# A change to a kernel

A Trainium2 kernel in raw Bass. Each change is traced through the code before it is run; then its result is given, and at the end why.

## The inputs

From the reference program:

~~~python
kernel_name = 'mk_adaln_d1_jaxref_r4_9f3fa3'
~~~

The reference program's inputs, by name, type and shape:

~~~text
L0_attn_x: float32 [1, 4096, 256]
L0_attn_mem: float32 [64, 256]
L0_attn_wq: float32 [256, 256]
L0_attn_wk: float32 [256, 256]
L0_attn_wv: float32 [256, 256]
L0_attn_wo: float32 [256, 256]
L0_attn_w1: float32 [1024, 256]
L0_attn_b1: float32 [1024]
L0_attn_w2: float32 [256, 1024]
L0_attn_b2: float32 [256]
L0_attn_lin1: float32 [256, 256]
L0_attn_lin2: float32 [256, 256]
L0_attn_alpha: float32 []
L0_attn_theta: float32 []
L0_ffn_wg: float32 [64, 256]
L0_ffn_shared_w1: float32 [1536, 256]
L0_ffn_shared_w2: float32 [256, 768]
L0_ffn_expert_w1: float32 [64, 1536, 256]
L0_ffn_expert_w2: float32 [64, 256, 768]
L0_c: float32 [1, 256]
L0_wmod: float32 [256, 1536]
~~~

## The kernel

This version passes the check below. Parts that the changes do not touch are left out, as marked.

~~~python
import math
from contextlib import ExitStack
import concourse.bass as bass
from concourse import mybir
F32 = mybir.dt.float32
F32R = mybir.dt.float32r
BF16 = mybir.dt.bfloat16
I32 = mybir.dt.int32
U32 = mybir.dt.uint32
ALU = mybir.AluOpType
ACT = mybir.ActivationFunctionType
AX = mybir.AxisListType.X
P = 128
D = 256
DC = D // P
HID = 1024
HC = HID // P
# ... lines 18 to 20 left out
TOKENS = 4096
TILES = TOKENS // P
CH = 512
TPC = CH // P
CHUNKS = TOKENS // CH
# ... lines 26 to 28 left out
FFN = 768
FC = FFN // P
CAP = 160
CAP_B = CAP - P
HALF = CAP // 2
ROW = D + E + 1
# ... lines 35 to 39 left out
def wait_past(engine, sem, value):
    if isinstance(value, int) and value <= 0:
        return
    engine.wait_ge(sem, value)
# ... lines 44 to 46 left out
def flat(a):
    names = "abcd"[:len(a.shape) - 1]
    return a.rearrange(f"p {' '.join(names)} -> p ({' '.join(names)})")
def mm_split(nc, out, w, x, first, last):
    pairs = ((w[0], x[0]), (w[0], x[1]), (w[1], x[0]))
    for i, (a, b) in enumerate(pairs):
        ins = nc.tensor.matmul(out, a, b, start=first and i == 0, stop=last and i == 2, skip_group_check=True)
    return ins
# ... lines 55 to 66 left out
def inverse_sqrt(dve, done, calls, y, var, t):
# ... lines 68 to 76 left out
    for k, op in enumerate(ops):
        op().then_inc(done, 1)
        dve.wait_ge(done, calls * RSQRT_OPS + k + 1)
def shared_buffers(nc, ctx, inner):
    def sb(where, name, shape, dt=F32):
        return where.enter_context(nc.sbuf_tensor(name, shape, dt))
    return {
        "mod": sb(ctx, "mod", [P, 6, D]),
        "ident": sb(ctx, "ident", [P, P]),
        "early": sb(ctx, "early", [P, HC * CH]),
        "last_row": sb(ctx, "last_row", [P, TPC, ROW]),
        "last_index": sb(ctx, "last_index", [P, TPC, TOPK], U32),
        "w1T": [sb(inner, f"w1T_{part}", [P, DC, HID], F32R) for part in ("high", "low")],
        "w2T": [sb(inner, f"w2T_{part}", [P, HC, D], F32R) for part in ("high", "low")],
        "b1c": sb(inner, "b1c", [P, HC]),
        "b2c": sb(inner, "b2c", [P, DC]),
        "pair": [sb(inner, f"pair_{part}", [P, HC, P], F32R) for part in ("high", "low")],
# ... lines 94 to 96 left out
def cut(pair, *at):
    return tuple(t[at] for t in pair)
def memory_stage(nc, T, buf, psum, S):
    with ExitStack() as ctx:
        def sb(name, shape, dt=F32):
            return ctx.enter_context(nc.sbuf_tensor("a_" + name, shape, dt))
        def split(name, shape):
            return sb(name + "_high", shape, F32R), sb(name + "_low", shape, F32R)
        w1T, w2T, mod, ident, b1c, b2c = (buf[k] for k in ("w1T", "w2T", "mod", "ident", "b1c", "b2c"))
        wqk = sb("wqk", [P, 2, DC, D])
        wv = split("wv", [P, DC, D])
        woT = sb("woT", [P, DC, D])
        w2n = split("w2n", [P, DC, HID])
# ... lines 110 to 132 left out
        xms = [split(f"xm{q}", [P, D]) for q in range(4)]
        xT = sb("xT", [P, DC, P])
        xTs = split("xT", [P, DC, P])
        qT = split("qT", [P, DC, P])
        kT = split("kT", [P, DC, 2, P])
# ... lines 138 to 149 left out
        h = flat(buf["last_row"][:])[:, 0:HID]
        e_sum = flat(buf["last_row"][:])[:, HID:HID + D]
        gp = sb("gp", [P, HID])
        hT = buf["pair"]
        e = sb("e", [P, D])
        es = [split(f"e{p}", [P, D]) for p in range(2)]
        eT = split("eT", [P, DC, P])
        with ExitStack() as at_first:
            raw = [at_first.enter_context(nc.sbuf_tensor(f"a_raw{i}", [P, HID], F32))[:] for i in range(8)]
        dzs = [split(f"dz{p}", [P, HID]) for p in range(2)]
        hsp = [split(f"h{p}", [P, HID]) for p in range(2)]
        dz_raw, h_raw, w2T_raw = raw[2:4], raw[6:8], raw[4:6]
        wmod = [a.rearrange("p (k n) -> p k n", k=DC) for a in raw[0:3]]
# ... lines 163 to 165 left out
        x_pre = [a.rearrange("p (t d) -> p t d", t=TPC)
                 for a in (dz_raw[1], h_raw[0], h_raw[1], dz_sum[:], raw[1], dz_raw[1], dz_raw[0], dz_raw[1])]
        def bank(b, n=CH):
            return psum[b][:, 0:n]
# ... lines 170 to 172 left out
        def mm(out, lhsT, rhs, first, last):
            return nc.tensor.matmul(out, lhsT, rhs, start=first, stop=last, skip_group_check=True)
# ... lines 175 to 190 left out
        def _(sp):
# ... lines 192 to 201 left out
            sp.dma_start(wmod[0], T["wmod"][:, :, 0:CH]).then_inc(S("wmod_in0"), 16)
# ... lines 203 to 208 left out
            for j in (1, 2):
                sp.dma_start(wmod[j], T["wmod"][:, :, j * CH:(j + 1) * CH]).then_inc(S(f"wmod_in{j}"), 16)
# ... lines 211 to 231 left out
            def clear_slots(i):
                part = bass.ds(i * CLEARED, CLEARED)
                for half, rows in enumerate((P, CAP_B)):
# ... lines 235 to 248 left out
            for half, rows in enumerate((P, CAP_B)):
# ... lines 250 to 262 left out
            sp.dma_start(first_xT(buf).rearrange("p (t d) -> p t d", t=TPC),
                         T["xT"][0:CH, :].rearrange("(t p) d -> p t d", p=P)).then_inc(S("xT_first"), 16)
# ... lines 265 to 270 left out
        def _(pool):
# ... lines 272 to 306 left out
            def weight_low(i, name, raw, pair):
                pool.wait_ge(S("w_high"), i)
                pool.tensor_tensor(flat(pair[1][:]), flat(raw[:]), flat(pair[0][:]).bitcast(F32), ALU.subtract)\
# ... lines 310 to 351 left out
        def _(act):
            act.wait_ge(S("cond_in"), 16)
            act.activation(cond_s[:], cond[:], ACT.Sigmoid).then_inc(S("cond_s"), 1)
            def weight_high(name, raw, high):
                act.wait_ge(S(name), 16)
                act.copy(high, raw).then_inc(S("w_high"), 1)
            def turned(n):
# ... lines 359 to 361 left out
                act.copy(flat(xT[:]), bank(6, D)).then_inc(S("xT"), 1)
                wait_past(act, S("z_mm"), 2 * n)
                act.copy(flat(xTs[0][:]), bank(6, D)).then_inc(S("xT_high"), 1)
# ... lines 365 to 369 left out
            def error_high(m, pm):
                act.wait_ge(S("e"), m + 1)
                wait_past(act, S("dW_mm"), 4 * m - 4 - 4 * pm)
                act.copy(es[pm][0][:], e[:]).then_inc(S("e_high"), 1)
                act.wait_ge(S("eT_mm"), m + 1)
                wait_past(act, S("dh_mm"), 2 * m)
                act.copy(flat(eT[0][:]), bank(2, D)).then_inc(S("eT_high"), 1)
                wait_past(act, S("swaT_out"), (m - 1) * 16)
                act.copy(flat(swaT[:]), psum[2][:, D:2 * D]).then_inc(S("swaT"), 1)
            def dz_high(m, pm):
# ... lines 380 to 386 left out
                elif not known(m, 2):
                    act.wait_ge(S("stats"), CHUNKS)
                for g in range(2):
                    act.wait_ge(S("dz"), 2 * m + g + 1)
                    act.copy(dzs[pm][0][:, g * CH:(g + 1) * CH], dz[:, g * CH:(g + 1) * CH])\
# ... lines 392 to 394 left out
            def body(n, q, pairs):
# ... lines 396 to 400 left out
                act.copy(flat(qT[0][:]), bank(0, D))
                act.copy(kT[0][:, :, p, :], psum[0][:, D:2 * D].rearrange("p (c t) -> p c t", c=DC))\
# ... lines 403 to 407 left out
                if known(n, 1):
                    act.wait_ge(S("v_mm"), n + 1)
                    wait_past(act, S("o_mm"), n)
                    act.copy(v[:, p, :], bank(1, D)).then_inc(S("v"), 1)
# ... lines 412 to 414 left out
                act.copy(xms[q][0][:], xm[:]).then_inc(S("xm_high"), 1)
# ... lines 416 to 424 left out
                if not known(n, 1):
                    act.wait_ge(S("v_mm"), n + 1)
                    act.copy(v[:, p, :], bank(1, D)).then_inc(S("v"), 1)
# ... lines 428 to 440 left out
                act.copy(flat(probT[:, 2:4, :, :]), bank(2)).then_inc(S("probT_hi"), 1)
                for g in range(2):
                    act.wait_ge(S("hT_mm"), 2 * n + g + 1)
                    wait_past(act, S("pred_mm"), n)
                    act.copy(flat(hT[0][:, 4 * g:4 * g + 4, :]), bank(3 + g)).then_inc(S("hT_high"), 1)
# ... lines 446 to 453 left out
                elif not known(n, 2):
                    act.wait_ge(S("stats"), 3)
                act.copy(hsp[p][0][:], h[:]).then_inc(S("h_high"), 1)
# ... lines 457 to 461 left out
                elif not known(n, 2):
# ... lines 463 to 467 left out
                act.copy(swa[:], psum[7][:, D:2 * D]).then_inc(S("swa"), 1)
# ... lines 469 to 475 left out
            act.copy(flat(hT[0][:]), first_xT(buf)).then_inc(S("xT_first_high"), 1)
            dz_high(LAST, 0)
            for j in range(4):
                act.wait_ge(S("dW"), 4 * (LAST - 1) + j + 1)
                k, part = j // 2, slice((j % 2) * CH, (j % 2 + 1) * CH)
                act.copy(w1T[0][:, k, part], dW1T[:, k, part]).then_inc(S("w_high"), 1)
            for g in range(4):
                act.wait_ge(S("w2T_mm"), g + 1)
                act.copy(flat(w2T[0][:, 2 * g:2 * g + 2, :]), bank(W2T_AT[g])).then_inc(S("w_high"), 1)
            act.wait_ge(S("w_high"), 14)
        @block.vector
        def _(dve):
            def weight_low(i, raw, pair):
                dve.wait_ge(S("w_high"), i)
                dve.tensor_tensor(pair[1], raw, pair[0].bitcast(F32), ALU.subtract).then_inc(S("w_low"), 1)
# ... lines 491 to 509 left out
            def deviations(call, chunks):
                cols = slice(chunks[0] * TPC, (chunks[-1] + 1) * TPC)
                dve.wait_ge(S("moments"), chunks[-1] + 1)
                inverse_sqrt(dve, S("rstd"), call, rstd[:, cols], moments[:, cols, 1], half[:, cols])
                dve.scalar_tensor_tensor(out=offset[:, cols], in0=moments[:, cols, 0], scalar=-1.0, in1=rstd[:, cols],
# ... lines 515 to 537 left out
            def grad_z(m):
# ... lines 539 to 542 left out
                for g in range(2):
                    dve.wait_ge(S("dh_mm"), 2 * m + g + 1)
                    dve.tensor_tensor(dz[:, g * CH:(g + 1) * CH], bank((7, 0)[g]), gp[:, g * CH:(g + 1) * CH],
                                      ALU.mult).then_inc(S("dz"), 1)
            def grad_z_low(m, pm):
                for g in range(2):
                    dve.wait_ge(S("dz_high"), 2 * m + g + 1)
                    c = slice(g * CH, (g + 1) * CH)
                    dve.tensor_tensor(dzs[pm][1][:, c], dz[:, c], dzs[pm][0][:, c].bitcast(F32), ALU.subtract)\
                       .then_inc(S("dz_low"), 1)
            def gather_dW(b, into, banks, js=range(4)):
                for j in js:
                    part = into[:, j // 2, (j % 2) * CH:(j % 2 + 1) * CH]
                    dve.wait_ge(S("dW_mm"), 4 * b + j + 1)
                    wait_past(dve, S("dW"), 4 * b + j - 7)
                    dve.tensor_tensor(part, part, bank(banks[j]), ALU.add).then_inc(S("dW"), 1)
# ... lines 559 to 561 left out
            def body(n, q, pairs):
# ... lines 563 to 590 left out
                for g in range(2):
# ... lines 592 to 594 left out
                    dve.tensor_tensor(zb[:, g * CH:(g + 1) * CH], bank(5 + g), b1row[:, g * CH:(g + 1) * CH], ALU.add)\
# ... lines 596 to 598 left out
                elif known(n, 2) and not known(n, 3):
# ... lines 600 to 627 left out
                for g in range(2):
                    if first:
                        weight_low(4 + g, w2T_raw[g], (halves(w2T[0])[g], halves(w2T[1])[g]))
                    dve.wait_ge(S("hT_high"), 2 * n + g + 1)
                    wait_past(dve, S("pred_mm"), n)
                    dve.tensor_tensor(flat(hT[1][:, 4 * g:4 * g + 4, :]), bank(3 + g),
                                      flat(hT[0][:, 4 * g:4 * g + 4, :]).bitcast(F32), ALU.subtract)\
                       .then_inc(S("hT_low"), 1)
# ... lines 636 to 649 left out
                elif not known(n, 2):
                    statistics(5)
                elif known(n, 3) and not known(n, 4):
                    deviations(1, range(1, CHUNKS))
# ... lines 654 to 675 left out
            dve.tensor_tensor(flat(hT[1][:]), first_xT(buf), flat(hT[0][:]).bitcast(F32), ALU.subtract)\
# ... lines 677 to 679 left out
            def w1_low(j):
                k, part = j // 2, slice((j % 2) * CH, (j % 2 + 1) * CH)
# ... lines 682 to 689 left out
            for b, at in ((b1c, slice(0, HC)), (b2c, slice(HC, HC + DC))):
                dve.scalar_tensor_tensor(out=b[:], in0=b[:], scalar=keep[:, 0:1], in1=psum[3][:, at],
# ... lines 692 to 695 left out
        def _(pe):
            pe.wait_ge(S("ident"), 1)
            def modulations(js):
                pe.wait_ge(S("cond_w"), 1)
                for j in js:
                    pe.wait_ge(S(f"wmod_in{j}"), 16)
                    for k in range(DC):
                        ins = mm(bank(MOD_BANK[j]), cond_w[:, k, :], wmod[j][:, k, :], k == 0, k == DC - 1)
# ... lines 704 to 720 left out
            def backward(m):
# ... lines 722 to 724 left out
                for g in range(2):
                    for k in range(DC):
                        ins = mm_split(nc, bank((7, 0)[g]), cut(eT, slice(None), k, slice(None)),
                                       cut(w2n, slice(None), k, slice(g * CH, (g + 1) * CH)), k == 0, k == DC - 1)
                    ins.then_inc(S("dh_mm"), 1)
            def gradient_w2(b, tiles, banks):
                pe.wait_ge(S("e_low"), b + len(tiles))
                pe.wait_ge(S("h_low"), b + len(tiles))
                for j in range(4):
                    yield j
                    for t in tiles:
                        ins = mm_split(nc, bank(banks[j]),
                                       cut(es[t], slice(None), slice((j // 2) * P, (j // 2 + 1) * P)),
                                       cut(hsp[t], slice(None), slice((j % 2) * CH, (j % 2 + 1) * CH)),
                                       t == tiles[0], t == tiles[-1])
                    ins.then_inc(S("dW_mm"), 1)
            def gradient_w1(b, tiles, banks):
                pe.wait_ge(S("xm_low"), b - 1 + len(tiles))
                pe.wait_ge(S("dz_low"), 2 * (b - 1 + len(tiles)))
                for j in range(4):
                    yield j
                    for t, at in enumerate(tiles):
                        ins = mm_split(nc, bank(banks[j]),
                                       cut(xms[at], slice(None), slice((j // 2) * P, (j // 2 + 1) * P)),
                                       cut(dzs[t], slice(None), slice((j % 2) * CH, (j % 2 + 1) * CH)),
                                       t == 0, at == tiles[-1])
                    ins.then_inc(S("dW_mm"), 1)
            def gradient(n, q):
# ... lines 753 to 756 left out
                for j in part:
                    if j == 0:
                        pe.wait_ge(S("v"), n + 1)
                    elif j == 1:
# ... lines 761 to 763 left out
            def values(n):
# ... lines 765 to 768 left out
                for k in range(DC):
                    ins = mm_split(nc, bank(1, D), cut(xTs, slice(None), k, slice(None)),
                                   cut(wv, slice(None), k, slice(None)), k == 0, k == DC - 1)
                ins.then_inc(S("v_mm"), 1)
            def hidden_layer(n, g, ks):
                for k in ks:
                    ins = mm_split(nc, bank(5 + g), cut(xTs, slice(None), k, slice(None)),
                                   cut(w1T, slice(None), k, slice(g * CH, (g + 1) * CH)), k == 0, k == DC - 1)
                if ks[-1] == DC - 1:
                    ins.then_inc(S("z_mm"), 1)
            def body(n, q, pairs):
# ... lines 780 to 784 left out
                for j in range(4):
                    for k in range(DC):
                        ins = mm(psum[0][:, j * P:(j + 1) * P], wqk[:, j // 2, k, (j % 2) * P:(j % 2 + 1) * P],
# ... lines 788 to 798 left out
                for c in range(DC):
                    for i, (left, right) in enumerate(((0, 0), (0, 1), (1, 0))):
                        for b in range(2):
                            rows = slice(b * DH, (b + 1) * DH)
                            ins = mm(psum[3 + b][:, c * D:(c + 1) * D], qT[left][rows, c, :], kT[right][rows, c, :, :],
# ... lines 804 to 845 left out
                for c in range(DC):
                    for t in range(2):
                        for b in range(2):
                            hd = 2 * c + b
                            ins = mm(psum[5][b * DH:(b + 1) * DH, c * P:(c + 1) * P],
# ... lines 851 to 855 left out
                for k in range(HC):
                    if k % 4 == 0:
                        pe.wait_ge(S("hT_low"), 2 * n + k // 4 + 1)
                        if first:
                            pe.wait_ge(S("w_low"), 4 + k // 4)
                    ins = mm_split(nc, bank(7, D), cut(hT, slice(None), k, slice(None)),
                                   cut(w2T, slice(None), k, slice(None)), k == 0, k == HC - 1)
# ... lines 863 to 866 left out
                for k in range(DC):
                    ins = mm(psum[7][:, D:2 * D], oT[:, k, :], woT[:, k, :], k == 0, k == DC - 1)
# ... lines 869 to 871 left out
            def last_w1(at, t, first, last):
                for j in range(4):
                    ins = mm_split(nc, bank(3 + j),
                                   cut(xms[at], slice(None), slice((j // 2) * P, (j // 2 + 1) * P)),
                                   cut(dzs[t], slice(None), slice((j % 2) * CH, (j % 2 + 1) * CH)), first, last)
# ... lines 877 to 904 left out
            for g in range(4):
                for j in (2 * g, 2 * g + 1):
                    ins = mm_split(nc, psum[W2T_AT[g]][:, (j % 2) * D:(j % 2 + 1) * D],
                                   cut(hsp[0], slice(None), slice(j * P, (j + 1) * P)),
                                   cut(es[0], slice(None), slice(None)), False, j % 2 == 1)
# ... lines 910 to 913 left out
            for j in range(HC):
                mm(psum[3][:, j:j + 1], dz_sum[:, j * P:(j + 1) * P], ones[:, 0:1], True, True)
            for j in range(DC):
                ins = mm(psum[3][:, HC + j:HC + j + 1], e_sum[:, j * P:(j + 1) * P], ones[:, 0:1], True, True)
            ins.then_inc(S("db_mm"), 1)
def token_stage(nc, T, buf, psum, S):
    with ExitStack() as ctx:
        def sb(name, shape, dt=F32):
            return ctx.enter_context(nc.sbuf_tensor("b_" + name, shape, dt))
        def split(name, shape):
            return sb(name + "_high", shape, F32R), sb(name + "_low", shape, F32R)
# ... lines 925 to 932 stand in the diff
        token = sb("token", [P, TPC], I32)
        carry = sb("carry", [P, E])
        xT = sb("xT", [P, TPC, D])
        xTs = [t[:].rearrange("p j n -> p (j n)").rearrange("p (t d) -> p t d", t=TPC) for t in buf["pair"]]
        swaT = sb("swaT", [P, TPC, D])
        hidden = buf["early"][:].rearrange("p (j n) -> p j n", j=HC)
        h2 = split("h2", [P, HC, CH])
        om = sb("om", [P, TPC, D])
        g1 = sb("g1", [P, TPC, D])
        g2 = sb("g2", [P, TPC, D])
        x = sb("x", [P, TPC, D])
        x2 = sb("x2", [P, TPC, D])
        stats = sb("stats", [P, TPC, 6])
        moments = sb("moments", [P, TPC, 2])
        rstd = sb("rstd", [P, TPC])
# ... lines 948 to 954 stand in the diff
        gsum = sb("gsum", [P, TPC])
        grec = sb("grec", [P, TPC])
        top = sb("top", [P, TPC, TOPK])
        rest = sb("rest", [P, TPC, E])
        chosen = sb("chosen", [P, TPC, E])
        chosen_b = sb("chosen_b", [P, TPC, E], BF16)
        wsum = sb("wsum", [P, TPC])
# ... lines 962 to 967 left out
        row = sb("row", [P, TPC, ROW])
        def bank(b, n=CH):
            return psum[b][:, 0:n]
        def mm(out, lhsT, rhs, first, last):
            return nc.tensor.matmul(out, lhsT, rhs, start=first, stop=last, skip_group_check=True)
        def wide(a, n):
            return a.unsqueeze(2).to_broadcast([P, TPC, n])
        def rows_of(a):
            return a.unsqueeze(1).to_broadcast([P, TPC, D])
        def block_of(a, k):
# ... lines 978 to 992 stand in the diff
        swaT_tiles = T["swaT"].rearrange("(c t p) d -> p (c t) d", p=P, t=TPC)
        out_rows = T["out"][0:TOKENS, :].rearrange("(c t p) d -> p (c t) d", p=P, t=TPC)
        BANK_Z = range(8)
        BANK_FIRST = [3, 4, 5, 6] + W2T_AT
        BANK_SH = [2, 3, 4, 5, 6, 7, 0, 1, 2, 3, 4, 5]
        BANK_END = [2, 3, 4, 5, 0, 1, 6, 7, 2, 3, 4, 5]
        LIST = 16 * TPC * TOPK
        block = ctx.enter_context(nc.Block())
        @block.sync
        def _(sp):
# ... lines 1003 to 1006 left out
                sp.dma_start(xT[:], xT_tiles[:, tiles(c), :]).then_inc(S("xT_in"), 16)
            def load_swaT(c):
                wait_past(sp, S("parts"), c)
                sp.dma_start(swaT[:], swaT_tiles[:, tiles(c), :]).then_inc(S("swaT_in"), 16)
            def load(c):
                wait_past(sp, S("x2"), c)
                sp.dma_start(x[:], x_rows[:, tiles(c), :]).then_inc(S("x_in"), 16)
# ... lines 1014 to 1028 stand in the diff
            with sp.Fori(1, CHUNKS - 2) as c:
                load_xT(c + 2)
                load_swaT(c + 1)
                store(c)
                load(c + 1)
            load_swaT(CHUNKS - 1)
# ... lines 1035 to 1041 stand in the diff
            sp.wait_ge(S("level0"), 16 * TPC)
            sp.dma_start(first_rows(buf), slot_rows(T, 0)).then_inc(S("x_first"), 16)
            sp.wait_ge(S("base_out"), 16 * (CHUNKS - 1))
            sp.wait_ge(S("w1_first"), 16)
            sp.wait_ge(S("x_first"), 16)
        @block.gpsimd
        def _(pool):
            pool.memset(before[:], 1.0)
# ... lines 1050 to 1056 left out
            pool.iota(token[:], pattern=[[P, TPC]], base=0, channel_multiplier=1).then_inc(S("route_const"), 1)
            def tokens(c, row):
                if not isinstance(c, int) or c > 1:
                    wait_apart(pool, S("row_out"), (c - 1) * LIST, S("passed_pool"))
                pool.tensor_copy(row[:, :, D + E:ROW].bitcast(I32), token[:].unsqueeze(2)).then_inc(S("row_id"), 1)
                wait_apart(pool, S("row_id"), c, S("passed_pool"))
                pool.tensor_scalar(token[:], token[:], float(CH), None, ALU.add).then_inc(S("token"), 1)
                wait_apart(pool, S("token"), c, S("passed_pool"))
            def scatter(c, row, index, ks, done):
                wait_apart(pool, S("weight"), c, S("passed_pool"))
                wait_apart(pool, S("row_x"), c, S("passed_pool"))
# ... lines 1068 to 1074 stand in the diff
                tokens(c, row)
                scatter(c, row, index, range(TOPK), lambda k: S("row_out"))
            tokens(CHUNKS, buf["last_row"])
            scatter(CHUNKS, buf["last_row"], buf["last_index"], range(HELD), lambda k: S(f"level{k}"))
            pool.wait_ge(S("row_out"), (CHUNKS - 1) * LIST)
            for k in range(HELD):
                pool.wait_ge(S(f"level{k}"), 16 * TPC)
        @block.scalar
        def _(act):
            def late(c):
                for g in range(2):
# ... lines 1086 to 1109 stand in the diff
                act.copy(xTs[0][:], xT[:]).then_inc(S("xT_high"), 1)
            def body(c, after, more):
# ... lines 1112 to 1118 stand in the diff
                        act.wait_ge(S("h2"), c * HC + j)
                        wait_past(act, S("om_mm"), 2 * c)
# ... lines 1121 to 1130 stand in the diff
                    copy_rows(c, hm, row)
                for g, (dst, banks) in enumerate(((g1, (5, 6)), (g2, (7, 0)))):
                    for m in range(DC):
                        act.wait_ge(S("lin_mm"), c * 4 + 2 * g + m + 1)
                        wait_past(act, S("mT_mm"), 2 * c)
                        if g == 1:
                            wait_past(act, S("base_out"), (c - 1) * 16)
                        act.activation(block_of(dst, m), by_tile(bank(banks[m])), ACT.Sigmoid)\
                           .then_inc(S("gated"), 1)
# ... lines 1140 to 1148 stand in the diff
            body(CHUNKS - 1, True, False)
            late(CHUNKS)
            act.copy(buf["last_row"][:, :, 0:D], hm_last[:]).then_inc(S("row_x"), 1)
            late_shared(CHUNKS, BANK_END)
        @block.vector
        def _(dve):
            def clamps():
                dve.tensor_scalar(mod[:, 4, :], mod[:, 4, :], 1.0, None, ALU.add)
                clamp = hm
                for j, g in enumerate((2, 5)):
# ... lines 1159 to 1168 left out
            dve.wait_ge(S("route_const"), 1)
            def low(out, raw, high):
                return dve.tensor_tensor(out, raw, high.bitcast(F32), ALU.subtract)
            def x_low(c):
                dve.wait_ge(S("xT_high"), c)
                low(xTs[1][:], xT[:], xTs[0][:]).then_inc(S("xT_low"), 1)
            def h2_low(c):
                for g in range(4):
                    dve.wait_ge(S("h2_high"), c * HC + 2 * g + 2)
                    part = slice(2 * g, 2 * g + 2)
                    low(flat(h2[1][:, part, :]), flat(hidden[:, part, :]), flat(h2[0][:, part, :]))\
                        .then_inc(S("h2_low"), 1)
            def route(c, row):
                lp = bank(2, TPC * E).rearrange("p (t e) -> p t e", t=TPC)
                dve.wait_ge(S("gate_mm"), c)
# ... lines 1184 to 1191 stand in the diff
                dve.reciprocal(grec[:], gsum[:]).then_inc(S("grec"), 1)
                dve.wait_ge(S("grec"), c)
                dve.tensor_tensor(gate[:], gate[:], wide(grec[:], E), ALU.mult).then_inc(S("gate"), 1)
                wait_apart(dve, S("gate"), c, S("passed_dve"))
                for t in range(TPC):
                    ins = dve.max(top[:, t, :], gate[:, t, :])
                ins.then_inc(S("top"), 1)
                wait_apart(dve, S("top"), c, S("passed_dve"))
# ... lines 1200 to 1210 left out
                if row is not buf["last_row"]:
                    wait_past(dve, S("row_out"), (c - 1) * LIST)
                dve.tensor_tensor(row[:, :, D:D + E], gate[:], wide(wrec[:], E), ALU.mult).then_inc(S("weight"), 1)
# ... lines 1214 to 1233 left out
                if index is not buf["last_index"]:
                    wait_past(dve, S("row_out"), (c - 1) * LIST)
                dve.tensor_scalar(index[:], slot8[:], -1.0, float(E * CAP), ALU.mult, ALU.add).then_inc(S("index"), 1)
            def merge(c):
                dve.wait_ge(S("gated"), 4 * c + 2)
                dve.tensor_tensor(g1[:], g1[:], swaT[:], ALU.mult)
                dve.wait_ge(S("gated"), 4 * c + 4)
# ... lines 1241 to 1249 stand in the diff
                    dve.wait_ge(S("sh_mm"), (c - 1) * 2 * FC + 2 * j + 2)
# ... lines 1251 to 1259 stand in the diff
                    dve.wait_ge(S("so_mm"), 2 * c - 1 + g)
                    if not isinstance(c, int) or c < CHUNKS:
                        wait_past(dve, S("base_out"), (c - 1) * 16)
                    dve.tensor_tensor(base[:, 2 * g:2 * g + 2, :], bank(6 + g).rearrange("p (t d) -> p t d", t=2),
                                      mod[:, 5, :].unsqueeze(1).to_broadcast([P, 2, D]), ALU.mult)\
                       .then_inc(S("base_raw"), 1)
                    dve.wait_ge(S("base_raw"), 2 * c - 1 + g)
# ... lines 1267 to 1300 left out
            def body(c, after, more):
                h2_low(c)
                if after:
                    route(c, row)
                for m in range(DC):
                    dve.wait_ge(S("om_mm"), 2 * c + m + 1)
                    wait_past(dve, S("parts"), c)
                    dve.tensor_scalar(block_of(om, m), by_tile(bank(3 + m)), b2c[:, m:m + 1], None, ALU.add)\
                       .then_inc(S("om"), 1)
                if after:
# ... lines 1311 to 1324 stand in the diff
                    if after:
                        base_rows(c, c + 1, x2)
                    residual(c, x2, hm, False)
                else:
                    residual(c, x2_last, hm_last, True)
                    shared(c, BANK_SH)
            for g in range(4):
                low(flat(w2T[1][:, 2 * g:2 * g + 2, :]), bank(W2T_AT[g]), flat(w2T[0][:, 2 * g:2 * g + 2, :]))\
# ... lines 1333 to 1336 left out
            with dve.Fori(2, CHUNKS - 1) as c:
                body(c, True, True)
            body(CHUNKS - 1, True, False)
            route(CHUNKS, buf["last_row"])
            base_rows(CHUNKS - 1, CHUNKS, x2)
            slots_of(CHUNKS, buf["last_index"])
            shared(CHUNKS, BANK_END)
            base_rows(CHUNKS, CHUNKS, x2_last, last_base(buf))
        @block.tensor
        def _(pe):
# ... lines 1347 to 1355 left out
            def gates(c):
                pe.wait_ge(S("hT"), 2 * c)
                for t in range(TPC):
                    for k in range(DC):
                        ins = mm(psum[2][:, t * E:(t + 1) * E], hT[:, k, t * P:(t + 1) * P], wgT[:, k, :],
                                 k == 0, k == DC - 1)
                ins.then_inc(S("gate_mm"), 1)
            def ranks(c):
                pe.wait_ge(S("chosen"), c)
                flat = chosen_b[:].rearrange("p t e -> p (t e)")
                mm(psum[1][:, 0:TPC * E], every[:], flat, True, True)
                mm(psum[1][:, D:D + TPC * E], before[:], flat, True, True).then_inc(S("rank_mm"), 1)
            def shared_up(c, banks, step):
                for i in range(2 * FC):
                    j, part = i // 2, i % 2
                    step(i)
                    if i >= 8:
# ... lines 1373 to 1394 stand in the diff
                if i == 1:
                    pe.wait_ge(S("om"), 2 * c + 2)
                if i in (3, 4, 5, 6):
                    pe.wait_ge(S("gated"), 4 * c + i - 2)
                if i == 7:
                    pe.wait_ge(S("carry"), c * TPC)
            def after_merge(c, i):
# ... lines 1402 to 1411 left out
            def gate_of_attention(c, m):
                for k in range(DC):
                    ins = mm(bank(5 + m), linT[:, 0, k, m * P:(m + 1) * P], block_of(swaT, k), k == 0, k == DC - 1)
                ins.then_inc(S("lin_mm"), 1)
            def body(c, after, last=False):
                if after:
                    pe.wait_ge(S("xT_low"), c)
                for j in range(HC):
                    if not after and j >= 4:
# ... lines 1421 to 1423 left out
                    if j == 6 and after:
                        wait_past(pe, S("base_raw"), 2 * c - 2)
                    for k in range(DC):
                        ins = mm_split(nc, bank((BANK_Z if after else BANK_FIRST)[j]), cut(w1T, slice(None), k, slice(j * P, (j + 1) * P)),
                                       [block_of(a, k) for a in xTs], k == 0, k == DC - 1)
                    ins.then_inc(S("z_mm"), 1)
                if not after:
                    pe.wait_ge(S("lin_in"), 16)
                pe.wait_ge(S("swaT_in"), 16 * (c + 1))
                pe.wait_ge(S("h2"), c * HC + 6)
                gate_of_attention(c, 0)
                if after:
                    turn_rows(c, hm)
                pe.wait_ge(S("h2"), c * HC + 7)
                gate_of_attention(c, 1)
                if after:
                    gates(c)
                pe.wait_ge(S("h2"), c * HC + 5)
                for m in range(DC):
                    for k in range(HC):
                        if m == 0 and k % 2 == 0:
                            pe.wait_ge(S("h2_low"), c * 4 + k // 2 + 1)
                        ins = mm_split(nc, bank(3 + m), cut(w2T, slice(None), k, slice(m * P, (m + 1) * P)),
                                       cut(h2, slice(None), k, slice(None)), k == 0, k == HC - 1)
                    ins.then_inc(S("om_mm"), 1)
                if after:
                    ranks(c)
                for k in range(DC):
                    pe.wait_ge(S("om"), 2 * c + k + 1)
                    for m in range(DC):
                        ins = mm(bank((7, 0)[m]), linT[:, 1, k, m * P:(m + 1) * P], block_of(om, k), k == 0, k == DC - 1)
                        if k == DC - 1:
                            ins.then_inc(S("lin_mm"), 1)
                if after and not last:
                    shared_up(c, BANK_SH, lambda i: amid(c, i))
                    shared_down(c)
                if last:
                    pe.wait_ge(S("lg"), c)
                pe.wait_ge(S("merged"), c + 1)
                for g in range(2):
                    for b in range(4):
                        t, k = 2 * g + b // 2, b % 2
                        ins = turn(psum[2 + g][:, b * P:(b + 1) * P], g1[:, t, k * P:(k + 1) * P])
                    ins.then_inc(S("mT_mm"), 1)
                if last:
# ... lines 1469 to 1476 stand in the diff
            body(CHUNKS - 1, True, last=True)
            pe.wait_ge(S("gT"), (CHUNKS - 2) * FC + 4)
            turn_rows(CHUNKS, hm_last)
            pe.wait_ge(S("gT"), (CHUNKS - 2) * FC + 5)
            gates(CHUNKS)
            shared_down(CHUNKS - 1)
            ranks(CHUNKS)
            shared_up(CHUNKS, BANK_END, lambda i: at_end(CHUNKS, i))
            shared_down(CHUNKS)
def first_rows(buf):
    return flat(buf["mod"][0:HALF, 0:3, :])[:, 0:2 * ROW].rearrange("p (h d) -> p h d", h=2)
def last_base(buf):
    return buf["early"][:, DC * 2 * FFN:DC * 2 * FFN + TPC * D].rearrange("p (t d) -> p t d", t=TPC)
def slot_rows(T, n):
    return T["slots"][bass.ds(n * CAP, CAP), :].rearrange("(h p) d -> p h d", h=2)
def scatter_rows(pool, T, row, index, ks, last_slot, done):
    for k in ks:
        for t in range(TPC):
            pool.indirect_dma_start(
                out=T["slots"], out_offset=bass.IndirectOffsetOnAxis(ap=index[:, t, k:k + 1], axis=0),
                in_=row[:, t, :], in_offset=None, bounds_check=last_slot, oob_is_err=False).then_inc(done(k), 16)
def expert_stage(nc, T, buf, psum, S):
    with ExitStack() as ctx:
        def sb(name, shape, dt=F32):
            return ctx.enter_context(nc.sbuf_tensor("c_" + name, shape, dt))
        mod, ident = buf["mod"], buf["ident"]
        w1 = [buf["early"][:, 0:DC * 2 * FFN].rearrange("p (k f) -> p k f", k=DC), sb("w1_1", [P, DC, 2 * FFN])]
        w2 = [sb(f"w2_{p}", [P, FC, D]) for p in range(2)]
        x = [first_rows(buf)] + [sb(f"x{q}", [HALF, 2, ROW])[:] for q in range(1, 4)]
        xT = [sb(f"xT{p}", [P, DC, CAP]) for p in range(2)]
        sil = sb("sil", [P, FC, CAP])
        gT = [sb(f"gT{p}", [P, FC, CAP]) for p in range(2)]
        yT = sb("yT", [P, DC, CAP])
        y = sb("y", [HALF, 2, D])
        H = FC // 2
        Y_BANK = (5, 7)
        def mm(out, lhsT, rhs, first, last):
            return nc.tensor.matmul(out, lhsT, rhs, start=first, stop=last, skip_group_check=True)
# ... lines 1515 to 1548 left out
        def _(act):
            def y_cols(n):
                for m in range(DC):
                    act.wait_ge(S("y_mm"), n + 1)
                    wait_past(act, S("yR_mm"), n)
                    ins = act.copy(yT[:, m, :], psum[Y_BANK[m]][:, 0:CAP])
                ins.then_inc(S("yT"), 1)
            def step(n, q, rows_in, weights_in):
# ... lines 1557 to 1559 left out
                act.copy(flat(xT[p][:]), psum[0][:, 0:DC * CAP]).then_inc(S("xT"), 1)
                if not isinstance(n, int) or n >= 1:
                    y_cols(n - 1)
                for g in range(2):
                    act.wait_ge(S("h_mm"), 4 * n + 2 * g + 1)
                    wait_past(act, S("gT"), 2 * n - 1 + g)
                    act.activation(flat(sil[:, g * H:(g + 1) * H, :]), psum[1 + 2 * g][:, 0:H * CAP], ACT.Silu)\
                       .then_inc(S("sil"), 1)
# ... lines 1568 to 1570 left out
        def _(dve):
# ... lines 1572 to 1579 left out
            def step(n, q, rows_in, weights_in):
                p = q % 2
                for g in range(2):
                    dve.wait_ge(S("sil"), 2 * n + g + 1)
                    dve.wait_ge(S("h_mm"), 4 * n + 2 * g + 2)
                    wait_past(dve, S("y_mm"), n - 1)
                    dve.tensor_tensor(flat(gT[p][:, g * H:(g + 1) * H, :]), psum[2 + 2 * g][:, 0:H * CAP],
                                      flat(sil[:, g * H:(g + 1) * H, :]), ALU.mult).then_inc(S("gT"), 1)
# ... lines 1588 to 1592 left out
        def _(pool):
            last_row = pool.to_reg(TOKENS + CAP - 1)
            def step(n, q, rows_in, weights_in):
                wait_past(pool, S("added"), n * 32)
                wait_apart(pool, S("y"), n + 1, S("passed_pool"))
                for h in range(2):
                    token = x[q][:, h, D + E:ROW].bitcast(U32)
                    pool.indirect_dma_start(
                        out=T["out"], out_offset=bass.IndirectOffsetOnAxis(ap=token, axis=0),
                        in_=y[:, h, :], in_offset=None, bounds_check=last_row, oob_is_err=True,
                        compute_op=ALU.add).then_inc(S("added"), 16)
            last_slot = pool.to_reg(E * CAP - 1)
            scatter_rows(pool, T, buf["last_row"], buf["last_index"], range(HELD, TOPK), last_slot,
# ... lines 1606 to 1610 left out
        def _(pe):
# ... lines 1612 to 1619 left out
            def up(n, p, weights_in):
                wait_past(pe, S(f"w1_in{p}"), (weights_in - (1 - p)) * 16)
                pe.wait_ge(S("xT"), n + 1)
                for g in range(2):
                    for part in range(2):
                        wait_past(pe, S("sil" if part == 0 else "gT"), 2 * n - 1 + g)
                        for j in range(H):
                            col = ((FC if part == 0 else 0) + g * H + j) * P
                            for k in range(DC):
                                ins = mm(psum[1 + 2 * g + part][:, j * CAP:(j + 1) * CAP], w1[p][:, k, col:col + P],
                                         xT[p][:, k, :], k == 0, k == DC - 1)
                        ins.then_inc(S("h_mm"), 1)
            def down(n, p, weights_in):
                pe.wait_ge(S(f"w2_in{p}"), weights_in * 16)
                wait_past(pe, S("yT"), n)
                for g in range(2):
                    pe.wait_ge(S("gT"), 2 * n + g + 1)
                    for m in range(DC):
                        for k in range(g * H, (g + 1) * H):
                            ins = mm(psum[Y_BANK[m]][:, 0:CAP], w2[p][:, k, m * P:(m + 1) * P], gT[p][:, k, :],
                                     k == 0, k == FC - 1)
# ... lines 1641 to 1661 left out
def build(nc, T):
# ... lines 1663 to 1666 left out
    with ExitStack() as ctx:
        psum = [ctx.enter_context(nc.psum_tensor(f"bank{b}", [P, CH], F32)) for b in range(8)]
# ... lines 1669 to 1673 left out
def kernel(**inputs):
# ... lines 1675 to 1678 left out
    def split(w):
        k, n = w.shape
        return np.ascontiguousarray(w.reshape(k // P, P, n).transpose(1, 0, 2))
    w = {k[len("L0_"):]: v for k, v in a.items()}
    e1, e2 = w["ffn_expert_w1"], w["ffn_expert_w2"]
    arrays = {
        "x": w["attn_x"].reshape(TOKENS, D),
        "mem": w["attn_mem"],
        "wqkT": np.ascontiguousarray(np.stack([split(w["attn_wq"].T), split(w["attn_wk"].T)], axis=1)),
        "wvT": split(w["attn_wv"].T),
        "woT": split(w["attn_wo"].T),
        "w1T": split(w["attn_w1"].T),
        "w2T": split(w["attn_w2"].T),
        "w2n": split(w["attn_w2"]),
# ... lines 1693 to 1698 left out
        "linT": np.ascontiguousarray(np.stack([split(w["attn_lin1"].T), split(w["attn_lin2"].T)], axis=1)),
        "wgT": split(w["ffn_wg"].T),
        "s1T": split(w["ffn_shared_w1"].T),
        "s2T": split(w["ffn_shared_w2"].T),
        "e1T": np.ascontiguousarray(e1.reshape(E, 2 * FFN, DC, P).transpose(0, 3, 2, 1)),
        "e2T": np.ascontiguousarray(e2.reshape(E, D, FC, P).transpose(0, 3, 2, 1)),
        "c": np.ascontiguousarray(w["c"].reshape(DC, P).T),
        "wmod": split(w["wmod"]),
    }
    nc = bacc.Bacc("TRN2", target_bir_lowering=False, num_devices=1)
    T = {k: nc.dram_tensor("in_" + k, v.shape, mybir.dt.from_np(v.dtype), kind="ExternalInput").ap()
# ... lines 1710 to 1717 left out
~~~

## The check

Each version is built for the chip and then run in the instruction-level simulator with its race detector on. The run must end, and the outputs must be finite and agree with the reference within bounds. A version can fail by a data race, a semaphore race, a deadlock, NaN or inf, wrong values, a read of memory that it has not written, or a refusal by the build. The simulator fills memory that was never written with NaN and refuses most reads of bytes that still belong to an earlier tile.

## Change 1, to the kernel above

~~~diff
--- before.py
+++ after.py
@@ -925,8 +925,9 @@
         w1T, w2T, mod, ident, b1c, b2c = (buf[k] for k in ("w1T", "w2T", "mod", "ident", "b1c", "b2c"))
         linT = sb("linT", [P, 2, DC, D])
         wgT = sb("wgT", [P, DC, E])
-        s1T = split("s1T", [P, DC, 2 * FFN])
-        s2T = split("s2T", [P, FC, D])
+        s1T = sb("s1T", [P, DC, 2 * FFN])
+        s2T = sb("s2T", [P, FC, D])
+        gT = sb("gT", [P, FC, CH])
         before = sb("before", [P, P], BF16)
         every = sb("every", [P, P], BF16)
         slot_base = sb("slot_base", [P, E])
@@ -948,7 +949,6 @@
         half = sb("half", [P, TPC])
         hm = sb("hm", [P, TPC, D])
         hT = sb("hT", [P, DC, CH])
-        hTs = split("hT", [P, DC, CH])
         lg = sb("lg", [P, TPC, E])
         lmax = sb("lmax", [P, TPC])
         gate = sb("gate", [P, TPC, E])
@@ -978,15 +978,8 @@
             return a[:, :, k * P:(k + 1) * P]
         def by_tile(a):
             return a.rearrange("p (t n) -> p t n", t=TPC)
-        gT, sil, gTs = hidden, [hidden[:, FC + p, :] for p in range(2)], h2
+        sil = [hidden[:, FC + p, :] for p in range(2)]
         x2_last, hm_last = xT, swaT
-        s1_flat = [flat(t[:]) for t in s1T]
-        s1_raw, at = [], 0
-        for t in (row, buf["last_row"], hT):
-            n = min(math.prod(t.shape[1:]), DC * 2 * FFN - at)
-            s1_raw.append((slice(at, at + n), flat(t[:])[:, 0:n]))
-            at += n
-        s2_raw = hidden[:, 0:FC // 2, :].rearrange("p j n -> p (j n)")
         base = g2
         x_rows = T["x"].rearrange("(c t p) d -> p (c t) d", p=P, t=TPC)
         xT_tiles = T["xT"].rearrange("(c t p) d -> p (c t) d", p=P, t=TPC)
@@ -1014,15 +1007,13 @@
             def store(c):
                 sp.wait_ge(S("base"), 2 * c)
                 sp.dma_start(out_rows[:, tiles(c - 1), :], base[:]).then_inc(S("base_out"), 16)
-            for cols, raw in s1_raw:
-                sp.dma_start(raw, T["s1T"].rearrange("p k n -> p (k n)")[:, cols]).then_inc(S("s1_in"), 16)
             load_swaT(0)
             sp.dma_start(linT[:], T["linT"]).then_inc(S("lin_in"), 16)
             sp.dma_start(wgT[:], T["wgT"]).then_inc(S("wg_in"), 16)
             load(0)
             load_xT(1)
-            sp.wait_ge(S("h2_low"), 4)
-            sp.dma_start(s2_raw, T["s2T"].rearrange("p k n -> p (k n)")).then_inc(S("s2_in"), 16)
+            sp.dma_start(s1T[:], T["s1T"]).then_inc(S("s1_in"), 16)
+            sp.dma_start(s2T[:], T["s2T"]).then_inc(S("s2_in"), 16)
             load_xT(2)
             load_swaT(1)
             load(1)
@@ -1035,7 +1026,7 @@
             store(CHUNKS - 2)
             load(CHUNKS - 1)
             store(CHUNKS - 1)
-            sp.wait_ge(S("gT_low"), CHUNKS * FC)
+            sp.wait_ge(S("h2_low"), 4 * CHUNKS)
             sp.dma_start(buf["early"][:, 0:DC * 2 * FFN], T["e1T"][0].rearrange("p k f -> p (k f)"))\
               .then_inc(S("w1_first"), 16)
             sp.wait_ge(S("row_out"), (CHUNKS - 1) * LIST)
@@ -1068,7 +1059,6 @@
                 wait_apart(pool, S("index"), c, S("passed_pool"))
                 scatter_rows(pool, T, row, index, ks, last_slot, done)
             last_slot = pool.to_reg(E * CAP - 1)
-            pool.wait_ge(S("s1_low"), len(s1_raw))
             tokens(1, row)
             scatter(1, row, index, range(TOPK), lambda k: S("row_out"))
             with pool.Fori(2, CHUNKS) as c:
@@ -1086,24 +1076,16 @@
                     act.wait_ge(S("hT_mm"), 2 * c - 1 + g)
                     act.copy(hT[:, :, g * D:(g + 1) * D],
                              bank(g).rearrange("p (k t) -> p k t", k=DC)).then_inc(S("hT"), 1)
-                act.wait_ge(S("hT"), 2 * c)
-                act.copy(flat(hTs[0][:]), flat(hT[:])).then_inc(S("hT_high"), 1)
                 act.wait_ge(S("lg"), c)
                 act.activation(gate[:], lg[:], ACT.Exp).then_inc(S("gate_exp"), 1)
             def copy_rows(c, hm, row):
                 wait_past(act, S("row_out"), (c - 1) * LIST)
                 act.copy(row[:, :, 0:D], hm[:]).then_inc(S("row_x"), 1)
             def late_shared(c, banks):
-                def high(j):
-                    act.wait_ge(S("gT"), (c - 1) * FC + j + 1)
-                    act.copy(gTs[0][:, j, :], gT[:, j, :]).then_inc(S("gT_high"), 1)
                 for j in range(FC):
                     act.wait_ge(S("sh_mm"), (c - 1) * 2 * FC + 2 * j + 1)
                     wait_past(act, S("gT"), (c - 1) * FC + max(j - 1, 0))
                     act.activation(sil[j % 2], bank(banks[2 * j]), ACT.Silu).then_inc(S("sil"), 1)
-                    if j > 0:
-                        high(j - 1)
-                high(FC - 1)
             def x_high(c):
                 act.wait_ge(S("xT_in"), 16 * c)
                 wait_past(act, S("z_mm"), c * HC)
@@ -1112,7 +1094,8 @@
                 for j in range(HC + 1):
                     if j < HC:
                         act.wait_ge(S("z_mm"), c * HC + j + 1)
-                        wait_past(act, S("so_mm"), 2 * (c - 1))
+                        if j >= FC:
+                            wait_past(act, S("gT"), FC * (c - 1))
                         act.activation(hidden[:, j, :], bank((BANK_Z if after else BANK_FIRST)[j]), ACT.Silu, bias=b1c[:, j:j + 1])\
                            .then_inc(S("h2"), 1)
                     if j > 0:
@@ -1121,10 +1104,6 @@
                         act.copy(h2[0][:, j - 1, :], hidden[:, j - 1, :]).then_inc(S("h2_high"), 1)
                 if after:
                     late(c)
-                if not after:
-                    act.wait_ge(S("s1_in"), 16 * len(s1_raw))
-                    for cols, raw in s1_raw:
-                        act.copy(s1_flat[0][:, cols], raw).then_inc(S("s1_high"), 1)
                 if more:
                     x_high(c + 1)
                 if after:
@@ -1140,9 +1119,6 @@
                 if after:
                     late_shared(c, BANK_SH)
             body(0, False, True)
-            act.wait_ge(S("s2_in"), 16)
-            act.copy(flat(s2T[0][:]), s2_raw).then_inc(S("s2_high"), 1)
-            act.wait_ge(S("s2_low"), 1)
             body(1, True, True)
             with act.Fori(2, CHUNKS - 1) as c:
                 body(c, True, True)
@@ -1184,8 +1160,6 @@
                 dve.tensor_reduce(lmax[:], lp, AX, ALU.max).then_inc(S("lmax"), 1)
                 dve.wait_ge(S("lmax"), c)
                 dve.tensor_tensor(lg[:], lp, wide(lmax[:], E), ALU.subtract).then_inc(S("lg"), 1)
-                dve.wait_ge(S("hT_high"), c)
-                low(flat(hTs[1][:]), flat(hT[:]), flat(hTs[0][:])).then_inc(S("hT_low"), 1)
                 dve.wait_ge(S("gate_exp"), c)
                 dve.tensor_reduce(gsum[:], gate[:], AX, ALU.add).then_inc(S("gsum"), 1)
                 dve.wait_ge(S("gsum"), c)
@@ -1241,9 +1215,6 @@
                 dve.tensor_tensor(g2[:], g2[:], om[:], ALU.mult).then_inc(S("parts"), 1)
                 dve.wait_ge(S("parts"), c + 1)
                 dve.tensor_tensor(g1[:], g1[:], g2[:], ALU.add).then_inc(S("merged"), 1)
-            def gT_low(c, j):
-                dve.wait_ge(S("gT_high"), (c - 1) * FC + j + 1)
-                low(gTs[1][:, j, :], gT[:, j, :], gTs[0][:, j, :]).then_inc(S("gT_low"), 1)
             def shared(c, banks):
                 for j in range(FC):
                     dve.wait_ge(S("sil"), (c - 1) * FC + j + 1)
@@ -1251,9 +1222,6 @@
                     wait_past(dve, S("so_mm"), (c - 1) * 2)
                     dve.tensor_tensor(gT[:, j, :], bank(banks[2 * j + 1]), sil[j % 2], ALU.mult)\
                        .then_inc(S("gT"), 1)
-                    if j > 0:
-                        gT_low(c, j - 1)
-                gT_low(c, FC - 1)
             def base_rows(c, merges, x2, base=base):
                 dve.wait_ge(S("merged"), merges)
                 for g in range(2):
@@ -1311,14 +1279,7 @@
                     slots_of(c, index)
                 if after and more:
                     shared(c, BANK_SH)
-                elif not after:
-                    for i, (cols, raw) in enumerate(s1_raw):
-                        dve.wait_ge(S("s1_high"), i + 1)
-                        low(s1_flat[1][:, cols], raw, s1_flat[0][:, cols]).then_inc(S("s1_low"), 1)
                 merge(c)
-                if not after:
-                    dve.wait_ge(S("s2_high"), 1)
-                    low(flat(s2T[1][:]), s2_raw, flat(s2T[0][:])).then_inc(S("s2_low"), 1)
                 if more:
                     x_low(c + 1)
                 if more:
@@ -1373,22 +1334,19 @@
                         pe.wait_ge(S("gT"), (c - 1) * FC + (i - 8) // 2 + 1)
                     col = (FC + j if part == 0 else j) * P
                     for k in range(DC):
-                        ins = mm_split(nc, bank(banks[i]), cut(s1T, slice(None), k, slice(col, col + P)),
-                                       cut(hTs, slice(None), k, slice(None)), k == 0, k == DC - 1)
+                        ins = mm(bank(banks[i]), s1T[:, k, col:col + P], hT[:, k, :], k == 0, k == DC - 1)
                     ins.then_inc(S("sh_mm"), 1)
             def shared_down(c):
                 for g in range(2):
                     for t in range(2):
                         for k in range(FC):
                             if g == 0 and t == 0:
-                                pe.wait_ge(S("gT_low"), (c - 1) * FC + max(k, 2) + 1)
-                            ins = mm_split(nc, psum[6 + g][:, t * D:(t + 1) * D],
-                                           cut(gTs, slice(None), k, slice((2 * g + t) * P, (2 * g + t + 1) * P)),
-                                           cut(s2T, slice(None), k, slice(None)), k == 0, k == FC - 1)
+                                pe.wait_ge(S("gT"), (c - 1) * FC + max(k, 2) + 1)
+                            ins = mm(psum[6 + g][:, t * D:(t + 1) * D], gT[:, k, (2 * g + t) * P:(2 * g + t + 1) * P],
+                                     s2T[:, k, :], k == 0, k == FC - 1)
                     ins.then_inc(S("so_mm"), 1)
             def routed(c):
                 pe.wait_ge(S("lg"), c)
-                pe.wait_ge(S("hT_low"), c)
             def amid(c, i):
                 if i == 0:
                     routed(c)
@@ -1469,8 +1427,8 @@
                     shared_up(c, BANK_SH, lambda i: after_merge(c, i))
             body(0, False)
             pe.wait_ge(S("wg_in"), 16)
-            pe.wait_ge(S("s1_low"), len(s1_raw))
-            pe.wait_ge(S("s2_low"), 1)
+            pe.wait_ge(S("s1_in"), 16)
+            pe.wait_ge(S("s2_in"), 16)
             body(1, True)
             with pe.Fori(2, CHUNKS - 1) as c:
                 body(c, True)
~~~

### Trace

1. Hunks, in order.
- Allocation: `s1T` and `s2T` become single F32 tensors, `gT` becomes a new [P, 6, 512] tensor, and `hTs` goes.
- Aliases: `gT` no longer aliases `hidden`, nor `gTs` `h2`; `sil` stays `hidden[:, 6+p, :]`. The raw staging views go.
- SP: one load each for s1T and s2T. The load over `early` waits for `h2_low` 4*CHUNKS, formerly `gT_low`.
- Pool: the `s1_low` wait goes.
- ACT: the copies for hTs, gTs, s1T and s2T go. The `so_mm` wait in `body` becomes `gT` FC*(c-1), for j >= FC only.
- DVE: the low parts go (`hT_low`, `gT_low`, `s1_low`, `s2_low`).
- PE: `shared_up` and `shared_down` use plain F32 `mm`. `shared_down` waits on `gT` in place of `gT_low`, `routed` loses `hT_low`, and the weight waits become `s1_in` and `s2_in`.

2. Space. Removed per partition: s1T low 12288, s2T low 6144, hTs 8192 bytes. Added: gT 12288. The net is 14336 bytes less, so space is no concern.

3. Weights. `sp.dma_start(s1T[:], T["s1T"])` raises `s1_in` to 16, and s2T does the same with its own semaphore. PE waits for both before `body(1, True)`, the first use. Shapes match: `split` gives [128, 2, 1536] and [128, 6, 256]. F32 operands from SBUF into a 512-column or 256-column PSUM range fit one bank.

4. Does the early pool start now overwrite something? Its old wait protected `row` and `last_row` as staging. With the staging DMAs gone, no s1 data passes through `row`, `last_row` or `hT`, so the removed wait has nothing to protect.

5. hT is now read directly by `shared_up`. Can ACT overwrite it too soon? `late(c)` waits `hT_mm` 2*c-1+g. PE raises that in `turn_rows(c, ...)`, which follows `shared_up(c-1)` in PE's program. For c = 8, `turn_rows(CHUNKS, hm_last)` follows `body(7)`, which held `shared_up(7)`. The Trainium skill's TensorE page says matmuls start and complete in program order, so the reads are over. New data reaches PE by `pe.wait_ge(S("hT"), 2 * c)` in `gates`, ahead of `shared_up(c)`.

6. hidden rows 0..5 without the `so_mm` wait. Readers in chunk c-1 are ACT's copy and DVE's `h2_low`. ACT writes chunk c only after `z_mm` c*8+j+1, and PE issues that matmul after the om matmuls of c-1, which waited `h2_low` up to (c-1)*4+4. `h2_low` itself waited `h2_high`. Ordered.

7. hidden rows 6 and 7, shared with `sil`. For c = 1 the wait is 0 and no sil use exists yet. For c = 2 it is gT 6: chunk 1's last sil read is done. For c = 7 it is 36, from `shared(6)`. In the other direction `late_shared(c)` waits for `sh_mm`, which PE raises after the om matmuls waited all of `h2_low` for chunk c. Both directions are closed.

8. h2 and gT reuse. ACT rewrites `h2[0]` after `om_mm` 2*c; DVE rewrites `h2[1]` after `h2_high`. DVE rewrites gT after `so_mm` 2*(c-1), so `shared_down(c-1)` has finished.

9. The load over `early` covers 3072 floats, rows 0..5. `h2_low` reaches 32 after c = 7, which implies ACT's copies too. `last_base` covers rows 6 and 7 and is written after `so_mm` for c = 8, which implies all gT and hence all sil reads. Closed.

10. The removed `gT_low` also carried a PSUM order. Old DVE order: gT0; gT1, low0; gT2, low1; gT3, low2. A low count of 3 therefore implied gT3. Now `pe.wait_ge(S("gT"), (c - 1) * FC + max(k, 2) + 1)` with k = 0 implies only gT0 to gT2. Does any bank 6 or 7 use by `shared_up` reach j = 3?

11. BANK_SH = [2,3,4,5,6,7,0,1,2,3,4,5]: banks 6 and 7 are i = 4 and 5, so j = 2. gT +3 says ACT's Silu read of bank 6 and DVE's read of bank 7 are done. For c = 1, 2, ..., 6 this is exact. For c = 7 `shared_down(CHUNKS - 1)` follows a wait on gT (CHUNKS-2)*FC+5, which is stronger.

12. BANK_END = [2,3,4,5,0,1,6,7,2,3,4,5]: banks 6 and 7 are i = 6 and 7, so j = 3. With c = 8, base 42: ACT's `act.activation(sil[1], bank(6), ACT.Silu)` for j = 3 waits only for `sh_mm` 84+7 and gT 42+2. DVE's gT2, which brings gT to 45, waits sil 45, ACT's j = 2. ACT's j = 3 activation comes after that and is not implied.

13. PE at that time: `shared_up(8)` waits at most gT 42+2 at i = 10 and 11. Then `shared_down(8)` waits gT 45 and writes `psum[6][:, 0:D]` with k = 0, 1, 2. The wait for gT 46, which would imply sil 46 and thus ACT's bank 6 read, comes only at k = 3. So the first write to bank 6 has no order against the Silu read of all 512 columns. Bank 7 is safe, since g = 1 comes after gT 48.

14. Could the hook close it? The body of `at_end` is left out; it is called with i from 0 to 11 before the matmuls, and nothing printed shows a wait there for gT 46 or sil 46. On the clock, the i = 10 and 11 matmuls probably outlast the Silu, but elapsed time is no order. The PSUM page also treats a TensorE write and a ScalarE read of one bank as a collision.

15. Remaining: `routed` waits `lg`, DVE's last read of bank 2 in this route, so losing `hT_low` leaves bank 2 safe. For z of the next chunk, the shared-stage reads of banks 0..5 are covered by gT 6 at k = 5. No wait cycle was found: each new gT wait refers to an earlier increment already needed.

16. Forecast: values and termination look right. The one open fault is in the final `shared_down(CHUNKS)`, where PE's write to bank 6 is unordered with ACT's Silu read for j = 3. A race detector should report it; the unseen `at_end` is the main doubt.

Verdict before the run: it fails with a data race (chance of passing: 27 in 100).

### Result

The version failed with a data race.

~~~text
RaceCondition: Single-core race (core 0)
READ(b_token) without proper synchronization with prior op WRITE(b_token) which is Pool instruction #268, but this READ is only synchronized with Pool instructions through #265.
Prior Instruction I-3944 :  PL Iota out=[dt.int32@b_token_set:[[4, 128], [1, 4]]] pattern=[[128, 4]] base=0 channel_multiplier=1  update:S[b_route_const]++1
Current Instruction I-3947 :  PL TensorCopy out=[dt.int32@b_row_set+320:[[1284, 128], [321, 4]]] in=[dt.int32@b_token_set:[[4, 128], [1, 4]]]  update:S[b_row_id]++1
~~~

## Trying a fix

The message sets the Pool `TensorCopy` in `tokens(1, row)`, which reads `token`, against the `pool.iota` that wrote it, Pool #268. The read is synchronized only through #265. Iota raises `route_const`, but only DVE waits on that among the printed lines. Before the change Pool waited for `s1_low`; DVE raised it after its own `route_const` wait, so iota's completion reached Pool through DVE. Removing `pool.wait_ge(S("s1_low"), len(s1_raw))` cut that path. Pool needs `route_const` at 1 once, before `tokens(1, row)`; later chunks wait for `token`. The same slip sits in `shared_down`: `gT_low` at 3 implied gT3, `gT` at 3 does not, leaving the j = 3 Silu read of bank 6 unordered under `BANK_END`. A floor of `max(k, 3)` restores it.

~~~diff
--- before.py
+++ after.py
@@ -1060,4 +1060,5 @@
                 scatter_rows(pool, T, row, index, ks, last_slot, done)
             last_slot = pool.to_reg(E * CAP - 1)
+            pool.wait_ge(S("route_const"), 1)
             tokens(1, row)
             scatter(1, row, index, range(TOPK), lambda k: S("row_out"))
@@ -1342,5 +1343,5 @@
                         for k in range(FC):
                             if g == 0 and t == 0:
-                                pe.wait_ge(S("gT"), (c - 1) * FC + max(k, 2) + 1)
+                                pe.wait_ge(S("gT"), (c - 1) * FC + max(k, 3) + 1)
                             ins = mm(psum[6 + g][:, t * D:(t + 1) * D], gT[:, k, (2 * g + t) * P:(2 * g + t + 1) * P],
                                      s2T[:, k, :], k == 0, k == FC - 1)
~~~

`route_const` reaches 1 when iota completes, so the copy is ordered after the write. For c = 8 `gT` at 46 implies `sil` 46, which ends ACT's read of bank 6 before PE writes it. Neither wait can close a cycle: iota precedes its wait, and gT3 needs only matmuls already issued and the previous `so_mm`. Space is unchanged. The remaining risk is another order lost with the low-part semaphores, perhaps in left-out lines. Chance of passing: 84 in 100.

The patched version passed the check.

The run confirms that the two waits together pass the check; the patched version was not run on a chip. The iota wait cures the reported race. The `max(k, 3)` floor was not tested alone, and for c = 1 to 6 it adds more order than `BANK_SH` needs. The forecast's "gT3 needs only matmuls already issued and the previous `so_mm`" is false: it also waits for `sil`.

## Why change 1 failed

The message shows the rule of the check: this read needs a wait that covers the write, directly or through another engine, though both instructions are on Pool. Before the change, Pool's `s1_low` wait supplied that through DVE.

Chip harm is unsettled: both operands start at the same partition and cover 128, so each Q7 core reads what it wrote itself. The Trainium skill's GPSIMD page describes stale reads where a different core wrote the partitions.

The trace in hindsight. The race was forecast by a wrong cause: step 13's bank 6 pair in the final `shared_down(CHUNKS)`, not the token pair.

Step 4 is false: "the removed wait has nothing to protect". It ordered the iota before the token copy. Step 16 is false: "The one open fault is in the final `shared_down(CHUNKS)`"; the token race was open too.

Steps 10 to 13 recount: gT 42+3 = 45 admits the first bank 6 write, while the j = 3 Silu is implied only by gT 46. The patched version waits for 46 before that write. No run reported this pair, and none tested it alone, so it stays open whether the left-out `at_end` of step 14 already ordered it.

To carry over. When a staging path is removed together with its cross-engine wait, list every earlier instruction which that wait ordered transitively, including the waiting engine's own writes, here Pool's iota before Pool's copy.
